# Conditioned quantised feed-forward, gated recurrence and top-two expert mixture

A Trainium2 kernel in raw Bass, and a series of changes to it. Each change is traced through the code, then its result is given.

The kernel runs as a chain of stages, each a block with one instruction stream per engine and its own semaphores. Early stages quantise activations and weights, split them into high and low fp16 halves and multiply them into PSUM, with the scalar and vector engines emptying the banks. `stage_gru` walks 256 steps in tiles of eight: the tensor engine projects the next tile into the other set of `psg` banks while the recurrence on the current tile passes between the tensor, scalar and vector engines. Routing then ranks tokens, and `stage_experts` gathers rows, runs two matrix products per expert and scatters with accumulation. Ordering rests on counting semaphores, several of which start above zero to stand for free slots or an initial state.

## The inputs

The reference program's inputs, by name, type and shape:

~~~text
x: float32 [16, 256, 256]
cond_1024: float32 [16, 256]
L0_cond_weight_matrix: float32 [512, 256]
L0_cond_W_proj: float32 [256, 256]
L0_cond_b_proj: float32 [256]
L0_ffn_w_gate: float32 [768, 256]
L0_ffn_w_up: float32 [768, 256]
L0_ffn_w_down: float32 [256, 768]
L1_cond_W_z: float32 [256, 256]
L1_cond_U_z: float32 [256, 256]
L1_cond_C_z: float32 [256, 256]
L1_cond_b_z: float32 [256]
L1_cond_W_r: float32 [256, 256]
L1_cond_U_r: float32 [256, 256]
L1_cond_C_r: float32 [256, 256]
L1_cond_b_r: float32 [256]
L1_cond_W: float32 [256, 256]
L1_cond_U: float32 [256, 256]
L1_cond_C: float32 [256, 256]
L1_cond_b: float32 [256]
L1_ffn_gate_w: float32 [256, 8]
L1_ffn_c_fc: float32 [8, 256, 1024]
L1_ffn_fc_bias: float32 [8, 1, 1024]
L1_ffn_c_proj: float32 [8, 1024, 256]
L1_ffn_proj_bias: float32 [8, 1, 256]
~~~

## The kernel

This version passes the check below. Parts that the changes do not touch are left out, as marked.

~~~python
from contextlib import ExitStack
import numpy as np
import concourse.bass as bass
from concourse import mybir
F32 = mybir.dt.float32
F16 = mybir.dt.float16
I16 = mybir.dt.int16
U16 = mybir.dt.uint16
U32 = mybir.dt.uint32
ALU = mybir.AluOpType
ACT = mybir.ActivationFunctionType
X = mybir.AxisListType.X
P = 128
BATCH, STEPS, D = 16, 256, 256
N = BATCH * STEPS
K = D // P
F = 768
FO = F // P
BLK = 512
NB = N // BLK
NT = N // P
QBLOCK = 32
WCOLS = 3 * K * F
E, TOPK = 8, 2
H = 4 * D
HM = H // P
CAP = int(1.25 * N * TOPK / E)
CT = CAP // P
SLOT_TILES = E * CT
QMAX = 32767.0
TINY = 1e-12
SC = 256.0
INV2 = 1.0 / (SC * SC)
TILE_STEPS = P // BATCH
ROW = 2 * D + 2 * E
DUMMY = P
# ... lines 37 to 64 left out
class Space:
    def __init__(self, nc, ctx, tag):
        self.nc, self.ctx, self.tag = nc, ctx, tag
    def sb(self, name, shape, dt):
        return self.ctx.enter_context(self.nc.sbuf_tensor(f"{self.tag}_{name}", shape, dt))
    def ps(self, name, shape, dt=F32):
        return self.ctx.enter_context(self.nc.psum_tensor(f"{self.tag}_ps_{name}", shape, dt))
    def sem(self, name):
        return self.ctx.enter_context(self.nc.semaphore(f"{self.tag}_{name}"))
def pair_products(wh, wl, xh, xl):
    return ((wh, xh), (wl, xh), (wh, xl))
def stage_logits(nc, a, keep):
    x0h, x0l, wTh, wTl, scal, cst = keep["x0h"], keep["x0l"], keep["wTh"], keep["wTl"], keep["scal"], keep["cst"]
    with ExitStack() as ctx:
# ... lines 79 to 86 left out
        L = s.sb("L", [P, K, N], F32)
# ... lines 88 to 103 left out
        NG = WCOLS // BLK
# ... lines 105 to 110 left out
        with nc.Block() as block:
            @block.sync
            def _(sp):
                sp.dma_start(cst[:], a["consts"]).then_inc(d_small, 16)
                sp.dma_start(condT[:], a["condT"].rearrange("(k p) b -> p k b", p=P)).then_inc(d_small, 16)
                sp.dma_start(wproj[:], a["W_proj"].rearrange("(k p) n -> p k n", p=P)).then_inc(d_small, 16)
                sp.dma_start(wcond[:], a["weight_matrix"].rearrange("(k p) n -> p k n", p=P)).then_inc(d_small, 16)
                sp.dma_start(bproj[:], a["b_proj"]).then_inc(d_small, 16)
                xT = a["xT"].rearrange("(k p) n -> p k n", p=P)
                with sp.Fori(0, NB // 2) as i:
                    for par in range(2):
                        sp.wait_ge(L_mm, 2 * i + par + 1)
                        sp.dma_start(xin[:, par], xT[:, :, bass.ds((2 * i + par) * BLK, BLK)]).then_inc(d_x[par], 16)
            @block.scalar
            def _(act):
                up = wraw[:, 0:FO * D].rearrange("p (o n) -> p o n", o=FO)
                gate = wraw[:, FO * D:2 * FO * D].rearrange("p (o n) -> p o n", o=FO)
                down = wraw[:, 2 * FO * D:].rearrange("p (o n) -> p o n", o=K)
                act.dma_start(up, a["w_up"].rearrange("(o p) n -> p o n", p=P)).then_inc(d_w, 16)
                act.dma_start(gate, a["w_gate"].rearrange("(o p) n -> p o n", p=P)).then_inc(d_w, 16)
                act.dma_start(down, a["w_down"].rearrange("(o p) n -> p o n", p=P)).then_inc(d_w, 16)
                act.wait_ge(u_mm, 1)
                for m in range(K):
                    act.activation(uT[:, m], ps_set[:, m * BATCH:(m + 1) * BATCH], ACT.Gelu,
                                   bias=bproj[:, m:m + 1]).then_inc(u_done, 1)
                act.wait_ge(v_mm, 1)
                act.activation(vT[:], ps_set[:, K * BATCH:2 * K * BATCH], ACT.Copy).then_inc(v_done, 1)
                for g in range(NG):
                    act.wait_ge(w_tr, g + 1)
                    act.activation(wTh[:, g * BLK:(g + 1) * BLK], ps_w[g % 2][:], ACT.Copy).then_inc(w_hi, 1)
                with act.Fori(0, NB) as j:
                    act.wait_ge(q_done, j + 1)
                    act.activation(x0h[:, :, bass.ds(j * BLK, BLK)], q[:],
                                   ACT.Copy).then_inc(hi_done, 1)
            @block.tensor
            def _(pe):
# ... lines 147 to 170 left out
                for g in range(NG):
                    if g >= 2:
                        pe.wait_ge(w_lo, g - 1)
                    for n in range(4):
                        c0 = source(4 * g + n)
# ... lines 176 to 178 left out
            def _(pool):
                pool.memset(x0h[:, :, N:N + P], 0.0).then_inc(pad, 1)
                pool.memset(x0l[:, :, N:N + P], 0.0).then_inc(pad, 1)
                pool.wait_ge(mx_own, 1)
                pool.partition_all_reduce(allmax[:, 1:2], allmax[:, 0:1], P, bass.bass_isa.ReduceOp.max).then_inc(mx_all, 1)
                pool.wait_ge(pad, 2)
            @block.vector
            def _(dve):
# ... lines 187 to 196 left out
                c.step(dve.tensor_tensor(w3, w3, wscale[:, 2].unsqueeze(2).to_broadcast(wide), ALU.mult))
                c.step(dve.tensor_scalar(wint[:], wraw[:], 7.0, -8.0, ALU.min, ALU.max))
                dve.tensor_tensor(w3, i3, wscale[:, 3].unsqueeze(2).to_broadcast(wide), ALU.mult).then_inc(w_deq, 1)
                dve.wait_ge(v_done, 1)
# ... lines 201 to 212 left out
                for g in range(NG):
                    dve.wait_ge(w_hi, g + 1)
                    dve.tensor_tensor(wTl[:, g * BLK:(g + 1) * BLK], ps_w[g % 2][:], wTh[:, g * BLK:(g + 1) * BLK],
                                      ALU.subtract).then_inc(w_lo, 1)
                dve.wait_ge(sc_own, NB)
                dve.tensor_reduce(allmax[:, 0:1], blkmax[:], X, ALU.max).then_inc(mx_own, 1)
# ... lines 219 to 221 left out
                c.step(dve.reciprocal(scal[:, S_TMP:S_TMP + 1], scal[:, S_X:S_X + 1]))
                dve.sem_inc(lo_done, 1)
                with dve.Fori(0, NB) as j:
                    dve.wait_ge(lo_done, j + 1)
                    dve.tensor_scalar(q[:], L[:, :, bass.ds(j * BLK, BLK)], scal[:, S_TMP:S_TMP + 1], QMAX, ALU.mult,
                                      ALU.min).then_inc(q_done, 1)
                    dve.wait_ge(hi_done, j + 1)
                    dve.tensor_tensor(x0l[:, :, bass.ds(j * BLK, BLK)], q[:], x0h[:, :, bass.ds(j * BLK, BLK)],
# ... lines 230 to 232 left out
def column(scal, n):
    return scal[:, n:n + 1]
def stage_gate_up(nc, a, keep):
    x0h, x0l, wTh, wTl, scal = keep["x0h"], keep["x0l"], keep["wTh"], keep["wTl"], keep["scal"]
    qup, R = keep["qup"], keep["R"]
    RING = 6
    with ExitStack() as ctx:
# ... lines 240 to 250 left out
        UNITS = 2 * FO
# ... lines 252 to 264 left out
        with nc.Block() as block:
            @block.tensor
            def _(pe):
                products(pe, mm0, rd0)
                pe.wait_ge(rd0, RING + NB * UNITS)
                products(pe, mm1, rd1)
            @block.gpsimd
            def _(pool):
                pool.wait_ge(own_max, 1)
                pool.partition_all_reduce(scal[:, S_ALLU:S_ALLG + 1], scal[:, S_PU:S_PG + 1], P,
                                          bass.bass_isa.ReduceOp.max).then_inc(all_max, 1)
                pool.wait_ge(r_all, 1)
                pool.partition_all_reduce(column(scal, S_MXB), column(scal, S_MXA), P,
                                          bass.bass_isa.ReduceOp.max).then_inc(all_max, 1)
            @block.scalar
            def _(act):
                act.sem_inc(rd1, RING)
                act.wait_ge(sc_ready, 1)
                with act.Fori(0, NB) as j:
                    for u in range(UNITS):
                        act.wait_ge(mm1, UNITS * j + u + 1)
                        mat, o = divmod(u, FO)
                        if mat == 0:
                            act.activation(qup[:, o, bass.ds(j * BLK, BLK)], ps[u % RING][:], ACT.Copy,
                                           scale=column(scal, S_CUP)).then_inc(rd1, 1)
                        else:
                            g = u % 2
                            act.wait_ge(R_done, FO * j + o + 1)
                            act.activation(gq[g][:], ps[u % RING][:], ACT.Copy, scale=column(scal, S_CGATE)).then_inc(rd1, 1)
                            act.wait_ge(rd1, UNITS * j + u + RING + 1)
                            act.activation(sg[g][:], gq[g][:], ACT.Sigmoid, scale=column(scal, S_GATE)).then_inc(sig_done, 1)
            @block.vector
            def _(dve):
                dve.sem_inc(rd0, RING)
                dve.sem_inc(R_done, 2)
                with dve.Fori(0, NB) as j:
                    for u in range(UNITS):
# ... lines 302 to 316 left out
                with dve.Fori(0, NB) as j:
                    for o in range(FO):
                        g = o % 2
                        n = FO * j + o
                        dve.wait_ge(sig_done, n + 1)
                        dve.tensor_scalar(sq[g][:], sg[g][:], 65536.0, 65535.0, ALU.mult, ALU.min).then_inc(sq_done, 1)
                        dve.wait_ge(sq_done, n + 1)
                        dve.tensor_tensor(R[:, o, bass.ds(j * BLK, BLK)], gq[g][:], sq[g][:], ALU.mult).then_inc(R_done, 1)
# ... lines 325 to 335 left out
def stage_product(nc, a, keep):
    scal, qup, R = keep["scal"], keep["qup"], keep["R"]
    PIECE = 1536
    NP = FO * N // PIECE
    with ExitStack() as ctx:
        s = Space(nc, ctx, "pr")
        q2 = [s.sb(f"q2{i}", [P, PIECE], I16) for i in range(2)]
        pmax = s.sb("pmax", [P, NP], F32)
        q2_done, p_done, pm, all_own, all_max, v_sc = (s.sem(n) for n in ("q2_done", "p_done", "pm", "all_own", "all_max", "v_sc"))
        Rf = R[:].rearrange("p o n -> p (o n)")
        uf = qup[:].rearrange("p o n -> p (o n)")
        with nc.Block() as block:
            @block.scalar
            def _(act):
                with act.Fori(0, NP // 2) as i:
                    for par in range(2):
                        n = 2 * i + par
                        act.wait_ge(p_done, n + 1)
                        act.activation(q2[par][:], Rf[:, bass.ds(n * PIECE, PIECE)], ACT.Copy,
                                       scale=column(scal, S_C2)).then_inc(q2_done, 1)
            @block.gpsimd
            def _(pool):
                pool.wait_ge(all_own, 1)
                pool.partition_all_reduce(column(scal, S_MXB), column(scal, S_MXA), P,
                                          bass.bass_isa.ReduceOp.max).then_inc(all_max, 1)
            @block.vector
            def _(dve):
                dve.sem_inc(p_done, 2)
                with dve.Fori(0, NP // 2) as i:
                    for par in range(2):
                        n = 2 * i + par
                        cols = bass.ds(n * PIECE, PIECE)
                        dve.wait_ge(q2_done, n + 1)
                        dve.tensor_tensor(Rf[:, cols], q2[par][:], uf[:, cols], ALU.mult).then_inc(p_done, 1)
                        dve.wait_ge(p_done, n + 3)
                        dve.tensor_reduce(pmax[:, bass.ds(n, 1)], Rf[:, cols], X, ALU.max, apply_absolute_value=True).then_inc(pm, 1)
                dve.wait_ge(pm, NP)
                dve.tensor_reduce(column(scal, S_MXA), pmax[:], X, ALU.max).then_inc(all_own, 1)
                dve.wait_ge(all_max, 1)
                c = Chain(dve, v_sc)
                c.step(dve.tensor_scalar(column(scal, S_O), column(scal, S_MXB), column(scal, S_US2), 1.0 / QMAX, ALU.mult, ALU.mult))
                c.step(dve.tensor_scalar(column(scal, S_O), column(scal, S_O), TINY, None, ALU.max))
                c.step(dve.reciprocal(column(scal, S_R), column(scal, S_O)))
                c.step(dve.tensor_tensor(column(scal, S_CO), column(scal, S_R), column(scal, S_US2), ALU.mult))
                c.step(dve.tensor_scalar(column(scal, S_DN), column(scal, S_O), 1.0 / SC, None, ALU.mult))
def stage_down(nc, a, keep):
    x1h, x1l, wTh, wTl, scal, R, cst = (keep[n] for n in ("x0h", "x0l", "wTh", "wTl", "scal", "R", "cst"))
    D0 = 2 * K * F
    with ExitStack() as ctx:
# ... lines 385 to 391 left out
        d_x = [s.sem(f"d_x{i}") for i in range(2)]
        d_out = s.sem("d_out")
        qo_done, qh_done, ql_done, mm, x1_done, hi_done, lo_done, tr, rows_done = (
            s.sem(n) for n in ("qo_done", "qh_done", "ql_done", "mm", "x1_done", "hi_done", "lo_done", "tr", "rows_done"))
        with nc.Block() as block:
            @block.sync
            def _(sp):
                xT = a["xT"].rearrange("(k p) n -> p k n", p=P)
                sp.dma_start(a["out"][N:N + DUMMY, :], cst[:, 0:D]).then_inc(d_out, 16)
                with sp.Fori(0, NB // 2) as i:
                    for par in range(2):
                        j = 2 * i + par
                        sp.wait_ge(x1_done, j + 1)
                        sp.dma_start(xin[par][:], xT[:, :, bass.ds(j * BLK, BLK)]).then_inc(d_x[par], 16)
                sp.wait_ge(d_out, 16 * (NB + 1))
            @block.scalar
            def _(act):
                def integers(j):
                    act.wait_ge(ql_done, j + 1)
                    act.activation(qo[:], R[:, :, bass.ds(j * BLK, BLK)], ACT.Copy, scale=column(scal, S_CO)).then_inc(qo_done, 1)
                act.sem_inc(rows_done, 1)
                with act.Fori(0, NB // 2) as i:
                    for par in range(2):
                        j = 2 * i + par
                        integers(j)
                        act.wait_ge(x1_done, j + 3)
                        act.activation(x1h[:, :, bass.ds(j * BLK, BLK)], x1[par][:], ACT.Copy, scale=SC).then_inc(hi_done, 1)
                        act.wait_ge(tr, j + 2)
                        act.wait_ge(d_out, 16 * j + 16)
                        for h in range(2):
                            r = act.activation(rows[:, 2 * h:2 * h + 2], ps_t[h][:], ACT.Copy)
                        r.then_inc(rows_done, 1)
                        act.wait_ge(rows_done, j + 2)
                        act.dma_start(a["out"][bass.ds(j * BLK, BLK), :].rearrange("(c p) n -> p c n", p=P), rows[:])\
                           .then_inc(d_out, 16)
            @block.tensor
            def _(pe):
                pe.sem_inc(mm, 1)
                pe.sem_inc(tr, 1)
                with pe.Fori(0, NB // 2) as i2:
                    for par in range(2):
                        j = 2 * i2 + par
                        pe.wait_ge(ql_done, j + 2)
                        pe.wait_ge(x1_done, j + 1)
                        for m in range(K):
                            i = 0
                            for k in range(FO):
                                w0 = D0 + k * D + m * P
                                for w, xx in pair_products(wTh[:, w0:w0 + P], wTl[:, w0:w0 + P], qh[:, k], ql[:, k]):
                                    ins = pe.matmul(ps_d[par][m][:], w, xx, start=(i == 0), stop=(i == 3 * FO - 1))
                                    i += 1
                        ins.then_inc(mm, 1)
                        pe.wait_ge(x1_done, j + 3)
                        pe.wait_ge(rows_done, j + 1)
                        for c in range(4):
                            for k in range(K):
                                ins = pe.transpose(ps_t[c // 2][:, c % 2, k * P:(k + 1) * P], x1[par][:, k, c * P:(c + 1) * P],
                                                   cst[:, C_ID:C_ID + P])
                        ins.then_inc(tr, 1)
            @block.vector
            def _(dve):
                dve.sem_inc(x1_done, 2)
                dve.sem_inc(ql_done, 1)
                with dve.Fori(0, NB // 2) as i:
                    for par in range(2):
# ... lines 457 to 460 left out
                        dve.wait_ge(qh_done, j + 1)
                        dve.tensor_tensor(ql[:], qo[:], qh[:], ALU.subtract).then_inc(ql_done, 1)
                        dve.wait_ge(mm, j + 2)
                        dve.wait_ge(d_x[par], 16 * i + 16)
                        dve.wait_ge(tr, j + 1)
                        for m in range(K):
                            o = dve.scalar_tensor_tensor(out=x1[par][:, m], in0=ps_d[par][m][:], scalar=column(scal, S_DN),
                                                         in1=xin[par][:, m], op0=ALU.mult, op1=ALU.add)
                        o.then_inc(x1_done, 1)
                        dve.wait_ge(hi_done, j + 1)
                        dve.scalar_tensor_tensor(out=x1l[:, :, bass.ds(j * BLK, BLK)], in0=x1[par][:], scalar=SC,
# ... lines 472 to 474 left out
def stage_gru(nc, a, keep):
    x1h, x1l, cst, Lg = keep["x0h"], keep["x0l"], keep["cst"], keep["Lg"]
    table = keep["table"]
    G = 3
    R_, Z_, C_ = range(G)
    NC2 = NT // 2
    with ExitStack() as ctx:
# ... lines 482 to 496 left out
        r, z, th, rv, zc, av, mv = (s.sb(n, [P, K, BATCH], F32) for n in ("r", "z", "th", "rv", "zc", "av", "mv"))
        rhh, rhl = s.sb("rhh", [P, K, BATCH], F16), s.sb("rhl", [P, K, BATCH], F16)
        rows = [s.sb(f"rows{p}", [P, 2 * D], F16) for p in range(2)]
        psg = [[s.ps(f"g{g}{p}", [P, BLK]) for p in range(2)] for g in range(G)]
# ... lines 501 to 503 left out
        v_mm, setup, xc_ready, proj_done = s.sem("v_mm"), s.sem("setup"), s.sem("xc_ready"), s.sem("proj_done")
        r_mm, z_mm, c_mm, r_done, z_done, t_done = (s.sem(n) for n in ("r_mm", "z_mm", "c_mm", "r_done", "z_done", "t_done"))
        rh_hi, rh_lo, h_hi, h_lo, dv = (s.sem(n) for n in ("rh_hi", "rh_lo", "h_hi", "h_lo", "dv"))
        tile_mm, lg_read, row_done, init = s.sem("tile_mm"), s.sem("lg_read"), s.sem("row_done"), s.sem("init")
        def cols(step):
            return slice(step * BATCH, (step + 1) * BATCH)
        with nc.Block() as block:
            @block.sync
            def _(sp):
                sp.dma_start(condT[:], a["condT"].rearrange("(k p) b -> p k b", p=P)).then_inc(d_in, 16)
                sp.dma_start(bias[:], a["b_gru"]).then_inc(d_in, 16)
                sp.dma_start(gwraw[:], a["gate_w"].rearrange("(k p) e -> p k e", p=P)).then_inc(d_in, 16)
                for g in range(G):
                    sp.dma_start(cond_w[:, g], a["C_gru"][g].rearrange("(k p) n -> p k n", p=P)).then_inc(d_in, 16)
                    sp.dma_start(raw[:, 0, g], a["U_gru"][g].rearrange("(k p) n -> p k n", p=P)).then_inc(d_in, 16)
                    sp.dma_start(raw[:, 1, g], a["W_gru"][g].rearrange("(k p) n -> p k n", p=P)).then_inc(d_in, 16)
                sp.sem_inc(rows_free, 2)
                with sp.Fori(0, NC2) as i:
                    for par in range(2):
                        c = 2 * i + par
                        sp.wait_ge(row_done, c + 2)
                        sp.dma_start(table[bass.ds(c * P, P), 0:2 * D], rows[par][:].bitcast(U16)).then_inc(d_tab, 16)
                        sp.wait_ge(d_tab, 16 * c + 16)
                        sp.sem_inc(rows_free, 1)
                sp.wait_ge(row_done, NT + 2)
                sp.dma_start(table[NT * P:(NT + 1) * P, 0:2 * D], rows[0][:].bitcast(U16)).then_inc(d_tab, 16)
                sp.wait_ge(d_tab, 16 * (NT + 1))
            @block.gpsimd
            def _(pool):
                def fetch(c, par):
                    pool.tensor_copy(xc[par][:, 0], x1h[:, :, bass.ds(c * P, P)])
                    pool.tensor_copy(xc[par][:, 1], x1l[:, :, bass.ds(c * P, P)]).then_inc(xc_ready, 1)
                fetch(0, 0)
                with pool.Fori(0, NC2) as i:
                    for par in range(2):
                        c = 2 * i + par
                        pool.wait_ge(proj_done, c + 1)
                        fetch(c + 1, 1 - par)
            @block.tensor
            def _(pe):
                def share_of_x(par, lo, hi):
                    n = 0
                    for g in range(G):
                        for m in range(K):
                            out = psg[g][par][:, m * P:(m + 1) * P]
                            ms = slice(m * P, (m + 1) * P)
                            todo = [(w, x) for k in range(K) for w, x in
                                    pair_products(wh[:, 1, g, k, ms], wl[:, 1, g, k, ms], xc[par][:, 0, k], xc[par][:, 1, k])]
                            for v in (vh, vl):
                                todo.append((idsc[:], v[:, g * K + m].unsqueeze(1).to_broadcast([P, TILE_STEPS, BATCH])))
                            for j, (w, x) in enumerate(todo):
                                if lo <= n < hi:
                                    o = out.rearrange("p (t b) -> p t b", b=BATCH) if j >= 3 * K else out
                                    ins = pe.matmul(o, w, x, start=(m == 0 and j == 0), stop=True, skip_group_check=True)
                                n += 1
                    if hi == n:
                        ins.then_inc(proj_done, 1)
                def recurrence(g, par, step, high, low, low_ready):
                    outs = [psg[g][par][:, m * P + step * BATCH:m * P + (step + 1) * BATCH] for m in range(K)]
                    for m in range(K):
                        for k in range(K):
                            for w in (wh, wl):
                                pe.matmul(outs[m], w[:, 0, g, k, m * P:(m + 1) * P], high(k), start=False, stop=True,
                                          skip_group_check=True)
                    if low_ready:
                        pe.wait_ge(*low_ready)
                    for m in range(K):
                        for k in range(K):
                            ins = pe.matmul(outs[m], wh[:, 0, g, k, m * P:(m + 1) * P], low(k), start=False, stop=True,
                                            skip_group_check=True)
                    return ins
                def finished_tile(par):
                    for q, h in enumerate((hh[par], hl[par])):
                        for k in range(K):
                            pe.transpose(ps_t[:, (q * K + k) * P:(q * K + k + 1) * P], h[:, k], idh[:])
                    n = 0
                    for k in range(K):
                        for h, w in ((hh, gwh), (hl, gwh), (hh, gwl)):
                            ins = pe.matmul(ps_l[:, 0:E], h[par][:, k], w[:, k], start=(n == 0), stop=(n == 3 * K - 1))
                            n += 1
                    ins.then_inc(tile_mm, 1)
# ... lines 585 to 592 left out
                pe.wait_ge(setup, 1)
                pe.sem_inc(proj_done, 1)
                pe.wait_ge(xc_ready, 1)
                share_of_x(0, 0, 48)
                with pe.Fori(0, NC2) as i:
                    for par in range(2):
                        c = 2 * i + par
                        for st in range(TILE_STEPS):
                            t = TILE_STEPS * c + st
                            hp, hc = (par, cols(st - 1)) if st else (1 - par, cols(TILE_STEPS - 1))
                            pe.wait_ge(h_hi, t + 1)
                            recurrence(R_, par, st, lambda k: hh[hp][:, k, hc], lambda k: hl[hp][:, k, hc], (h_lo, t + 1))\
                                .then_inc(r_mm, 1)
                            recurrence(Z_, par, st, lambda k: hh[hp][:, k, hc], lambda k: hl[hp][:, k, hc], None)\
                                .then_inc(z_mm, 1)
                            if st == 0:
                                pe.wait_ge(xc_ready, c + 2)
                            share_of_x(1 - par, 6 * st, 6 * st + 6)
                            if st == 1:
                                pe.wait_ge(lg_read, c + 1)
                                pe.wait_ge(row_done, c + 1)
                                finished_tile(1 - par)
                            pe.wait_ge(rh_hi, t + 1)
                            recurrence(C_, par, st, lambda k: rhh[:, k], lambda k: rhl[:, k], (rh_lo, t + 1)).then_inc(c_mm, 1)
                pe.wait_ge(h_lo, STEPS + 1)
                pe.wait_ge(h_hi, STEPS + 1)
                pe.wait_ge(lg_read, NT + 1)
                pe.wait_ge(row_done, NT + 1)
                finished_tile(1)
            @block.scalar
            def _(act):
                def gate(g, par, st):
                    return psg[g][par][:, 0:K * P].rearrange("p (m t b) -> p m t b", m=K, b=BATCH)[:, :, st]
                def rows_piece(par, q):
                    return act.activation(rows[par][:, q * P:(q + 1) * P], ps_t[:, q * P:(q + 1) * P], ACT.Copy)
                act.sem_inc(row_done, 1)
                with act.Fori(0, NC2) as i:
                    for par in range(2):
                        c = 2 * i + par
                        for st in range(TILE_STEPS):
                            t = TILE_STEPS * c + st
                            act.wait_ge(r_mm, t + 1)
                            act.activation(r[:], gate(R_, par, st), ACT.Sigmoid, scale=INV2).then_inc(r_done, 1)
                            act.wait_ge(z_mm, t + 1)
                            act.activation(z[:], gate(Z_, par, st), ACT.Sigmoid, scale=INV2).then_inc(z_done, 1)
                            if 2 <= st < 6:
                                if st == 2:
                                    act.wait_ge(tile_mm, c + 1)
                                    act.wait_ge(rows_free, c + 1)
                                p = rows_piece(par, st - 2)
                                if st == 5:
                                    p.then_inc(row_done, 1)
                            act.wait_ge(c_mm, t + 1)
                            act.activation(th[:], gate(C_, par, st), ACT.Tanh, scale=INV2).then_inc(t_done, 1)
                act.wait_ge(tile_mm, NT + 1)
                act.wait_ge(rows_free, NT + 1)
                for q in range(2 * K):
                    p = rows_piece(0, q)
                p.then_inc(row_done, 1)
            @block.vector
            def _(dve):
# ... lines 654 to 661 left out
                c_.step(dve.memset(hl[1][:], 0.0))
                c_.link(dve.scalar_tensor_tensor(out=wl[:].rearrange("p a g k d -> p (a g k d)"), in0=raw[:].rearrange("p a g k d -> p (a g k d)"),
                                                 scalar=SC, in1=wh[:].rearrange("p a g k d -> p (a g k d)"),
                                                 op0=ALU.mult, op1=ALU.subtract))
                c_.link(dve.scalar_tensor_tensor(out=gwl[:], in0=gwraw[:], scalar=SC, in1=gwh[:], op0=ALU.mult, op1=ALU.subtract))
                dve.wait_ge(v_mm, 1)
                for n in range(G * K):
                    o = dve.tensor_scalar(vf[:, n], ps_l[:, n * BATCH:(n + 1) * BATCH], bias[:, n:n + 1], SC, ALU.add, ALU.mult)
                c_.step(o)
                c_.step(dve.tensor_copy(vh[:], vf[:]))
                c_.wait()
                dve.tensor_tensor(vl[:], vf[:], vh[:], ALU.subtract).then_inc(setup, 1)
                dve.sem_inc(h_hi, 1)
                dve.sem_inc(h_lo, 1)
                dve.sem_inc(lg_read, 1)
                def logits(c):
                    dve.wait_ge(tile_mm, c + 1)
                    dve.tensor_scalar(Lg[:, bass.ds(c, 1)], ps_l[:, 0:E].unsqueeze(1), INV2, None, ALU.mult).then_inc(lg_read, 1)
                with dve.Fori(0, NC2) as i:
                    for par in range(2):
                        c = 2 * i + par
                        for st in range(TILE_STEPS):
                            t = TILE_STEPS * c + st
                            dve.wait_ge(r_done, t + 1)
                            dve.tensor_tensor(rhh[:], r[:], Hf[:], ALU.mult).then_inc(rh_hi, 1)
                            dve.tensor_tensor(rv[:], r[:], Hf[:], ALU.mult).then_inc(dv, 1)
                            dve.wait_ge(rh_hi, t + 1)
                            dve.wait_ge(dv, 5 * t + 1)
                            dve.tensor_tensor(rhl[:], rv[:], rhh[:], ALU.subtract).then_inc(rh_lo, 1)
                            dve.wait_ge(z_done, t + 1)
                            dve.tensor_scalar(zc[:], z[:], -1.0, 1.0, ALU.mult, ALU.add).then_inc(dv, 1)
                            dve.wait_ge(dv, 5 * t + 2)
                            dve.tensor_tensor(av[:], zc[:], Hf[:], ALU.mult).then_inc(dv, 1)
                            if st == 3:
                                logits(c)
                            dve.wait_ge(dv, 5 * t + 3)
                            dve.wait_ge(t_done, t + 1)
                            dve.scalar_tensor_tensor(out=mv[:], in0=z[:], scalar=SC, in1=th[:], op0=ALU.mult, op1=ALU.mult)\
                                .then_inc(dv, 1)
                            dve.wait_ge(dv, 5 * t + 4)
                            dve.tensor_tensor(hh[par][:, :, cols(st)], mv[:], av[:], ALU.add).then_inc(h_hi, 1)
                            dve.tensor_tensor(Hf[:], mv[:], av[:], ALU.add).then_inc(dv, 1)
                            dve.wait_ge(h_hi, t + 2)
                            dve.wait_ge(dv, 5 * t + 5)
                            dve.tensor_tensor(hl[par][:, :, cols(st)], Hf[:], hh[par][:, :, cols(st)], ALU.subtract)\
                                .then_inc(h_lo, 1)
                logits(NT)
                dve.wait_ge(lg_read, NT + 2)
def stage_route(nc, a, keep):
    cst, Lg, table, gidx, sidx = keep["cst"], keep["Lg"], keep["table"], keep["gidx"], keep["sidx"]
    NQ = TOPK * NT
    QB = 16
    PAD = NT // 2
    with ExitStack() as ctx:
        s = Space(nc, ctx, "rt")
        M = s.sb("M", [P, TOPK, NT, E], F16)
        best = s.sb("best", [P, TOPK, NT], F32)
        first = s.sb("first", [P, TOPK, NT], F32)
        eq, L2 = s.sb("eq", [P, NT, E], F32), s.sb("L2", [P, NT, E], F32)
        pr = s.sb("pr", [P, 4, NT], F32)
# ... lines 722 to 739 left out
        L = Lg[:, 1:]
        rounds = [1 << d for d in range(NT.bit_length() - 1)]
        with nc.Block() as block:
            @block.sync
            def _(sp):
                sp.wait_ge(prob_ready, 1)
                sp.dma_start(table[P:, 2 * D:].rearrange("(i p) c -> p i c", p=P), prob2[:].bitcast(U16)).then_inc(d_prob, 16)
                sp.wait_ge(d_prob, 16)
            @block.scalar
            def _(act):
                act.wait_ge(exp_in, 1)
                act.activation(pr[:, 1], pr[:, 0], ACT.Exp).then_inc(exp_done, 1)
            @block.tensor
            def _(pe):
                pe.wait_ge(count_in, 1)
                last = scan[len(rounds) % 2]
                pe.matmul(ps_r[:], masks[:, 2], M[:].rearrange("p k i e -> p (k i e)"), start=True, stop=False, skip_group_check=True)
                for k in range(TOPK):
                    out = ps_r[:, k * NT * E:(k + 1) * NT * E].rearrange("p (i e) -> p i e", e=E)
                    pe.matmul(out, masks[:, 1], last[:, k, PAD:PAD + NT], start=False, stop=False, skip_group_check=True)
                    pe.matmul(out, masks[:, 0], total[:, k].unsqueeze(1).to_broadcast(wide), start=False, stop=False,
                              skip_group_check=True)
                pe.matmul(out, masks[:, 3], total[:, 0].unsqueeze(1).to_broadcast(wide), start=False, stop=True,
                          skip_group_check=True).then_inc(ranked, 1)
                for b in range(NQ // QB):
                    pe.wait_ge(ones_ready, b + 1)
                    for q in range(QB):
                        ins = pe.matmul(ps_i[:, 0:2 * SLOT_TILES], onelo[b % 2][:, q], val[b % 2][:, q].rearrange("p a n -> p (a n)"),
                                        start=(b == 0 and q == 0), stop=(b == NQ // QB - 1 and q == QB - 1))
                    ins.then_inc(ones_used, 1)
            @block.vector
            def _(dve):
# ... lines 772 to 794 left out
                for n, d in enumerate(rounds):
# ... lines 796 to 798 left out
                    c.wait()
                dve.sem_inc(count_in, 1)
                dve.wait_ge(exp_done, 1)
                c.step(dve.tensor_scalar(pr[:, 2], pr[:, 1], 1.0, None, ALU.add))
# ... lines 803 to 821 left out
                for b in range(NQ // QB):
# ... lines 823 to 833 left out
                    c.step(dve.tensor_scalar(val[b % 2][:, :, 1], onehi[:], cst[:, C_P1:C_P1 + 1], None, ALU.mult))
                    dve.sem_inc(ones_ready, 1)
                dve.wait_ge(ones_used, NQ // QB)
                c.step(dve.tensor_copy(gI[:], ps_i[:, SLOT_TILES:2 * SLOT_TILES]))
# ... lines 838 to 843 left out
def stage_experts(nc, a, keep):
    table, gidx, sidx, cst, out = keep["table"], keep["gidx"], keep["sidx"], keep["cst"], a["out"]
    GROUPS = [(0, 4), (4, 4), (8, CT - 8)]
    RFC, RG, RY = 4, 3, 4
    UNITS = len(GROUPS) * HM
    with ExitStack() as ctx:
# ... lines 850 to 869 left out
        ps_y = [s.ps(f"y{i}", [P, BLK]) for i in range(2)]
        d_b, d_w, d_s = s.sem("d_b"), s.sem("d_w"), s.sem("d_s")
        d_g = [s.sem(f"d_g{p}") for p in range(2)]
        idx_in, w_hi, w_lo, xt_mm, xt_done = (s.sem(n) for n in ("idx_in", "w_hi", "w_lo", "xt_mm", "xt_done"))
        fc_mm, gel_done, g_hi, g_lo, y_mm, y1_done, y_done, idr, stored, fb_in, w_in = (
            s.sem(n) for n in ("fc_mm", "gel_done", "g_hi", "g_lo", "y_mm", "y1_done", "y_done", "idr", "stored", "fb_in", "w_in"))
        def order(T, fc, proj):
            T(0), T(1), fc(0), T(2), fc(1), proj(0), fc(2), proj(1), proj(2)
        with nc.Block() as block:
            @block.sync
            def _(sp):
                sp.dma_start(fcb[:], a["fc_bias"]).then_inc(d_b, 16)
                sp.dma_start(pjb[:], a["proj_bias"].partition_broadcast(P)).then_inc(d_b, 16)
                with sp.Fori(0, E + 1) as e:
                    sp.wait_ge(w_lo, 2 * e + 1)
                    sp.dma_start(wst[0][:], a["c_fc"][bass.ds(e % E, 1)].squeeze(0).rearrange("(k p) n -> p k n", p=P)).then_inc(d_w, 16)
                    sp.dma_start(wst[1][:], a["c_proj"][bass.ds(e % E, 1)].squeeze(0).rearrange("(k p) n -> p k n", p=P)).then_inc(d_w, 16)
            @block.gpsimd
            def _(pool):
                def gathers(e, p):
                    n = e % E * CT
                    pool.tensor_copy(gi[p][:], gidx[:, bass.ds(n, CT)]).then_inc(idx_in, 1)
                    pool.tensor_copy(si[p][:], sidx[:, bass.ds(n, CT)]).then_inc(idx_in, 1)
                    pool.wait_ge(idx_in, 2 * e + 2)
                    pool.tensor_copy(fb[p][:], fcb[:, bass.ds(e % E * HM, HM)]).then_inc(fb_in, 1)
                    for t in range(CT):
                        pool.indirect_dma_start(out=got[p][:, t], out_offset=None, in_=table,
                                                in_offset=bass.IndirectOffsetOnAxis(ap=gi[p][:, t:t + 1], axis=0))\
                            .then_inc(d_g[p], 16)
                def scatters(e, p):
                    for t in range(CT):
                        n = e * CT + t
                        pool.wait_ge(y_done, n + 3)
                        pool.sem_inc(stored, 1)
                        pool.indirect_dma_start(out=out, out_offset=bass.IndirectOffsetOnAxis(ap=si[p][:, t:t + 1], axis=0),
                                                in_=y[(p * CT + t) % RY][:], in_offset=None, compute_op=ALU.add).then_inc(d_s, 16)
                        pool.wait_ge(d_s, 16 * n + 16)
                def weights(e, visit, p):
                    pool.wait_ge(d_g[p], 16 * CT * visit)
                    pool.tensor_copy(weight[p][:], got[p][:, :, 2 * D:].bitcast(F32)[:, :, bass.ds(e % E, 1)]).then_inc(w_in, 1)
                pool.wait_ge(d_b, 32)
                pool.sem_inc(stored, RY - 1)
                gathers(0, 0)
                weights(0, 1, 0)
                with pool.Fori(0, E // 2) as i:
                    for p in range(2):
                        e = 2 * i + p
                        gathers(e + 1, 1 - p)
                        scatters(e, p)
                        weights(e + 1, i + 1 + p, 1 - p)
            @block.tensor
            def _(pe):
                pe.sem_inc(y_mm, CT + 1)
                pe.wait_ge(idr, 1)
                with pe.Fori(0, E // 2) as i:
                    for p in range(2):
# ... lines 926 to 935 left out
                        def fc(g):
                            t0, nt = GROUPS[g]
                            pe.wait_ge(xt_done, CT * e + t0 + nt + 2)
                            if g == 0:
                                pe.wait_ge(w_lo, 2 * e + 3)
                            cols = slice(t0 * P, (t0 + nt) * P)
                            for m in range(HM):
# ... lines 943 to 965 left out
            def _(act):
                def split_high(e, p):
                    act.wait_ge(d_w, 32 * e + 32)
                    act.wait_ge(y_mm, CT * e + 1)
                    for j in range(2):
                        act.activation(wh[p][j][:], wst[j][:], ACT.Copy, scale=SC).then_inc(w_hi, 1)
                act.sem_inc(gel_done, RFC)
                act.sem_inc(y_done, 2)
                act.wait_ge(d_b, 32)
                split_high(0, 0)
                with act.Fori(0, E // 2) as i:
                    for p in range(2):
# ... lines 978 to 990 left out
                        def proj(g):
# ... lines 992 to 994 left out
                            for t in range(t0, t0 + nt):
                                act.wait_ge(y1_done, CT * e + t + 3)
                                act.wait_ge(stored, CT * e + t + 1)
                                act.activation(y[(p * CT + t) % RY][:], y1[t % 2][:], ACT.Copy,
                                               scale=weight[p][:, t]).then_inc(y_done, 1)
                        order(lambda g: None, fc, proj)
            @block.vector
            def _(dve):
                def split_low(e, p):
                    for j in range(2):
                        dve.wait_ge(w_hi, 2 * e + j + 1)
                        flat = [x[:].rearrange("p a b -> p (a b)") for x in (wl[p][j], wst[j], wh[p][j])]
                        dve.scalar_tensor_tensor(out=flat[0], in0=flat[1], scalar=SC, in1=flat[2], op0=ALU.mult,
                                                 op1=ALU.subtract).then_inc(w_lo, 1)
                dve.sem_inc(w_lo, 1)
                dve.sem_inc(xt_done, 2)
                dve.sem_inc(g_lo, RG)
                dve.sem_inc(y1_done, 2)
                dve.tensor_copy(idh[:], cst[:, C_ID:C_ID + P]).then_inc(idr, 1)
                dve.wait_ge(d_b, 32)
                split_low(0, 0)
                with dve.Fori(0, E // 2) as i:
                    for p in range(2):
# ... lines 1018 to 1037 left out
                        def proj(g):
                            t0, nt = GROUPS[g]
                            for t in range(t0, t0 + nt):
                                dve.wait_ge(y_mm, CT * e + t + 2 + CT)
                                dve.wait_ge(y_done, CT * e + t + 1)
                                dve.scalar_tensor_tensor(out=y1[t % 2][:], in0=ps_y[t % 2][:, 0:D], scalar=INV2,
                                                         in1=pjb[:, bass.ds(e * D, D)], op0=ALU.mult, op1=ALU.add).then_inc(y1_done, 1)
                        order(T, fc, proj)
def adaln_ffn_moe_kernel(nc, a, stages=99):
    with ExitStack() as ctx:
# ... lines 1048 to 1065 left out
        if stages > 4:
            keep["Lg"] = s0.sb("Lg", [P, NT + 1, E], F32)
            keep["gidx"], keep["sidx"] = (s0.sb(n, [P, SLOT_TILES], U32) for n in ("gidx", "sidx"))
            keep["table"] = nc.dram_tensor("state_rows", (P * (NT + 1), ROW), U16, kind="Internal").ap()
# ... lines 1070 to 1097 left out
def kernel(**inputs):
# ... lines 1099 to 1103 left out
    a = {n: nc.dram_tensor(f"in_{n}_dram", v.shape, mybir.dt.from_np(v.dtype), kind="ExternalInput").ap()
         for n, v in given.items()}
    a["out"] = nc.dram_tensor("out_0_dram", (N + DUMMY, D), F32, kind="ExternalOutput").ap()
# ... lines 1107 to 1111 left out
~~~

## The check

Each version is built for the chip and then run in the instruction-level simulator with its race detector on. The run must end, and the outputs must be finite and agree with the reference within bounds. A version can fail by a data race (a PSUM bank conflict among them), a semaphore race, a deadlock, NaN or inf, wrong values, a read of memory that it has not written, or a refusal by the build. The simulator fills memory that was never written with NaN and refuses most reads of bytes that still belong to an earlier tile.

## Change 1, to the kernel above

~~~diff
--- before.py
+++ after.py
@@ -685,7 +685,6 @@
                             dve.wait_ge(r_done, t + 1)
                             dve.tensor_tensor(rhh[:], r[:], Hf[:], ALU.mult).then_inc(rh_hi, 1)
                             dve.tensor_tensor(rv[:], r[:], Hf[:], ALU.mult).then_inc(dv, 1)
-                            dve.wait_ge(rh_hi, t + 1)
                             dve.wait_ge(dv, 5 * t + 1)
                             dve.tensor_tensor(rhl[:], rv[:], rhh[:], ALU.subtract).then_inc(rh_lo, 1)
                             dve.wait_ge(z_done, t + 1)
~~~

The change removes the vector engine's wait on `rh_hi` between the write of `rhh` and the subtraction that forms `rhl`, keeping the wait on `dv`. Two things are to be checked: whether the wait for `5 * t + 1` on `dv` orders the write of `rhh` before that subtraction reads it, and whether the tensor engine's own wait on `rh_hi` covers its reads of `rhh`.

The vector engine issues `rhh`, then `rv` with `.then_inc(dv, 1)`, then `dve.wait_ge(dv, 5 * t + 1)`, then the subtraction into `rhl`. `dv` gains five per step (`rv`, `zc`, `av`, `mv`, `Hf`), so `5 * t + 1` is the completion of this step's `rv`. That instruction was queued behind `rhh` on the same engine. The Trainium skill's page on VectorE reports stale reads between two consecutive vector instructions with no semaphore between them, and says one intervening instruction removes them. Here `rv` intervenes and its completion is awaited as well, so the subtraction reads a finished `rhh`.

The tensor engine keeps `pe.wait_ge(rh_hi, t + 1)` before the `C_` recurrence. `rh_hi` is raised by the `rhh` write itself, once per step, so `t + 1` is reached on completion of that write in step `t`. The low half is guarded by `(rh_lo, t + 1)` inside `recurrence`. The next write of `rhh` follows `t_done`, which follows `c_mm`, the last matmul of this recurrence. The tensor engine's reads are covered from both sides.

Verdict: it passes the check.

Result: the version passed the check.

## Change 2, to the kernel above

~~~diff
--- before.py
+++ after.py
@@ -694,7 +694,6 @@
                             dve.tensor_tensor(av[:], zc[:], Hf[:], ALU.mult).then_inc(dv, 1)
                             if st == 3:
                                 logits(c)
-                            dve.wait_ge(dv, 5 * t + 3)
                             dve.wait_ge(t_done, t + 1)
                             dve.scalar_tensor_tensor(out=mv[:], in0=z[:], scalar=SC, in1=th[:], op0=ALU.mult, op1=ALU.mult)\
                                 .then_inc(dv, 1)
~~~

The change removes the vector engine's wait for `5 * t + 3` on `dv` before it waits on `t_done` and writes `mv`. Two things are to be checked: whether `mv` is free of its earlier readers and its inputs `z` and `th` are complete when it is written, and whether the wait for `5 * t + 4` on `dv` orders the write of `av` before `hh` and `Hf` read it.

The instruction that writes `mv` reads only `z` and `th`; `av` is not among its operands. `dve.wait_ge(z_done, t + 1)` stands earlier in the step, before `zc`, and `dve.wait_ge(t_done, t + 1)` stands directly before the write, so both inputs are complete. The earlier readers of `mv` are the `hh` and `Hf` additions of step `t - 1`. `Hf` raised `dv` to `5 * t`, which the vector engine awaited before forming `hl`, and the `h_hi` wait beside it covered `hh`. No reader of the old `mv` remains.

`dv` gains exactly five per step: `rv`, `zc`, `av`, `mv`, `Hf`. From `5 * t` at the start of the step, `5 * t + 4` is a sum that needs all of the first four, and `Hf` cannot supply one because it is issued after that wait. `logits(c)` at `st == 3` raises `lg_read` and leaves `dv` alone. `dve.wait_ge(dv, 5 * t + 4)` therefore holds back `hh` and `Hf` until both `av` and `mv` have completed.

Verdict: it passes the check.

Result: the version passed the check.

## Change 3, to the kernel above

~~~diff
--- before.py
+++ after.py
@@ -360,14 +360,14 @@
                                           bass.bass_isa.ReduceOp.max).then_inc(all_max, 1)
             @block.vector
             def _(dve):
-                dve.sem_inc(p_done, 2)
+                dve.sem_inc(p_done, 1)
                 with dve.Fori(0, NP // 2) as i:
                     for par in range(2):
                         n = 2 * i + par
                         cols = bass.ds(n * PIECE, PIECE)
                         dve.wait_ge(q2_done, n + 1)
                         dve.tensor_tensor(Rf[:, cols], q2[par][:], uf[:, cols], ALU.mult).then_inc(p_done, 1)
-                        dve.wait_ge(p_done, n + 3)
+                        dve.wait_ge(p_done, n + 2)
                         dve.tensor_reduce(pmax[:, bass.ds(n, 1)], Rf[:, cols], X, ALU.max, apply_absolute_value=True).then_inc(pm, 1)
                 dve.wait_ge(pm, NP)
                 dve.tensor_reduce(column(scal, S_MXA), pmax[:], X, ALU.max).then_inc(all_own, 1)
@@ -401,27 +401,26 @@
                 with sp.Fori(0, NB // 2) as i:
                     for par in range(2):
                         j = 2 * i + par
-                        sp.wait_ge(x1_done, j + 1)
+                        sp.wait_ge(x1_done, j)
                         sp.dma_start(xin[par][:], xT[:, :, bass.ds(j * BLK, BLK)]).then_inc(d_x[par], 16)
                 sp.wait_ge(d_out, 16 * (NB + 1))
             @block.scalar
             def _(act):
                 def integers(j):
-                    act.wait_ge(ql_done, j + 1)
+                    act.wait_ge(ql_done, j)
                     act.activation(qo[:], R[:, :, bass.ds(j * BLK, BLK)], ACT.Copy, scale=column(scal, S_CO)).then_inc(qo_done, 1)
-                act.sem_inc(rows_done, 1)
                 with act.Fori(0, NB // 2) as i:
                     for par in range(2):
                         j = 2 * i + par
                         integers(j)
-                        act.wait_ge(x1_done, j + 3)
+                        act.wait_ge(x1_done, j + 2)
                         act.activation(x1h[:, :, bass.ds(j * BLK, BLK)], x1[par][:], ACT.Copy, scale=SC).then_inc(hi_done, 1)
-                        act.wait_ge(tr, j + 2)
+                        act.wait_ge(tr, j + 1)
                         act.wait_ge(d_out, 16 * j + 16)
                         for h in range(2):
                             r = act.activation(rows[:, 2 * h:2 * h + 2], ps_t[h][:], ACT.Copy)
                         r.then_inc(rows_done, 1)
-                        act.wait_ge(rows_done, j + 2)
+                        act.wait_ge(rows_done, j + 1)
                         act.dma_start(a["out"][bass.ds(j * BLK, BLK), :].rearrange("(c p) n -> p c n", p=P), rows[:])\
                            .then_inc(d_out, 16)
             @block.tensor
~~~

The change lowers the initial count of `p_done`, removes that of `rows_done`, and lowers by one several waits in `stage_product` and `stage_down`, among them those on `x1_done`, `ql_done` and `tr`. Two things are to be checked: whether the tensor engine's `rows_done` wait is reachable and protects `ps_t`, and whether the scalar engine's `x1_done` and `tr` waits cover block `j` of `x1` and `ps_t`.

`rows_done` now starts at 0, and the tensor engine waits for `j + 1` before its transposes into `ps_t`. The scalar engine supplies that count once its copy for block `j` is done. At block 0 its last waits before that copy are `tr` at 1, given by `pe.sem_inc(tr, 1)`, and `d_out` at 16, given by the transfer into the `DUMMY` rows. The wait is reachable, and it keeps the transposes of block `j` off `ps_t` until that copy has finished.

The copy itself, however, asks for `tr` at `j + 1`, which the transposes of block `j - 1` already bring. `x1_done` is also one short: `dve.sem_inc(x1_done, 2)` remains, so `act.wait_ge(x1_done, j + 2)` is met at block 0 with nothing computed. The vector engine's write of `x1[0]` would bring the count to 3.

Right after its first `qo`, the scalar engine reads `x1[0]` for `x1h`. The write of `x1[0]` still lies behind `qh`, `ql` and the matmuls. The early read of `ps_t` comes later on the same queue, and the loosened `qo` reuse bites from block 1 on. Unwritten `x1[0]` is read first.

Verdict: it reads memory that it has not written, or goes out of bounds.

Result: the version read memory that it had not written, or went out of bounds.

~~~text
RuntimeError: Attempt to read data for sbuf tensor dn_x10 (id: 44) accessed memory that's potentially conflicting with
  - ffn_qup (line 69, 
~~~
